# A change to a kernel

A Trainium2 kernel in raw Bass. Each change is traced through the code before it is run; then its result is given, and at the end why.

## The inputs

From the reference program:

~~~python
kernel_name = 'mk_xattn_seq_d1_seqx_r2_f32fa6'
~~~

The reference program's inputs, by name, type and shape:

~~~text
x: float32 [2, 2048, 640]
ctx_768: float32 [2, 128, 384]
L0_xattn_Wq: float32 [640, 640]
L0_xattn_Wk: float32 [384, 640]
L0_xattn_Wv: float32 [384, 640]
L0_xattn_Wq_ca: float32 [4, 640]
L0_xattn_Wk_ca: float32 [384, 640]
L0_xattn_Wv_ca: float32 [384, 640]
L0_xattn_Wout: float32 [640, 640]
L0_xattn_b_out: float32 [640]
~~~

## The kernel

This version passes the check below. Parts that the changes do not touch are left out, as marked.

~~~python
import numpy as np
import concourse.bass as bass
from concourse import mybir
from contextlib import ExitStack
F32, F32R = mybir.dt.float32, mybir.dt.float32r
ALU, ACT, AX = mybir.AluOpType, mybir.ActivationFunctionType, mybir.AxisListType
P = 128
B, S, H = 2, 2048, 640
NH, D = 8, 80
CAD = 384
NT = 4
NK = P - NT
SCALE = float(D) ** -0.5
TILES = S // P
KT = H // P
CT = CAD // P
SETS, R = 2, 4
# ... lines 18 to 20 left out
HALF = H // 2
CHUNKS = TILES // 2
ES = 2 * R
# ... lines 24 to 33 stand in the diff
    return [(i, c) for i in range(TILES)
# ... lines 35 to 40 stand in the diff
            return ctx.enter_context(nc.sbuf_tensor(name, shape, dt))
        def sem(name):
            return ctx.enter_context(nc.semaphore(name))
        ident = sb("ident", [P, P])
        one = sb("one", [P, 1])
# ... lines 46 to 53 stand in the diff
        xin = sb("xin", [P, 2, H])
        xb = sb("xb", [P, 4, R, D + 1])
# ... lines 56 to 62 left out
        with nc.sbuf_tensor("gk", [P, 4, P], F32R) as gk:
            pass
        p2x = sb("p2x", [P, TILES, NH, NT])
        with nc.sbuf_tensor("s2", [P, CT * NH, NT], F32) as s2, nc.sbuf_tensor("e2", [P, CT * NH, NT], F32) as e2:
# ... lines 67 to 73 stand in the diff
        r2 = sb("r2", [P, CT * NH])
        p2 = sb("p2", [P, CT, NH * NT])
        with nc.sbuf_tensor("ex", [P, TILES, NH, NK], F32) as ex:
# ... lines 77 to 106 stand in the diff
        def scores_of(u):
            return PS[:, 4 + 2 * u:6 + 2 * u, :]
# ... lines 109 to 111 left out
        def e_half(half):
            return half[:, 0:ES * CAD].rearrange("p (r n) -> p r n", r=ES)
        def xb_half(half):
# ... lines 115 to 122 stand in the diff
            return raws[:, :, n, half * R // 2:(half + 1) * R // 2, :]
        def nsum_of(h):
# ... lines 125 to 138 stand in the diff
        kv_ps, kv_made = sem("kv_ps"), sem("kv_made")
        raw_ps, raw_made_a, raw_made_d = sem("raw_ps"), sem("raw_made_a"), sem("raw_made_d")
        mmh_made, mml_made, mmg_hi, mmg_made, wk2_made = sem("mmh_made"), sem("mml_made"), sem("mmg_hi"), sem("mmg_made"), sem("wk2_made")
        x_in = [sem("x_in0"), sem("x_in1")]
        xT_ps, xTh_made, xTl_made = sem("xT_ps"), sem("xTh_made"), sem("xTl_made")
# ... lines 144 to 150 stand in the diff
        xh_made, xl_made, ehi_made, elo_made, elo3_made = (sem("xh_made"), sem("xl_made"), sem("ehi_made"), sem("elo_made"),
                                                           sem("elo3_made"))
        rows_zero, aTs_zero = sem("rows_zero"), sem("aTs_zero")
        kept, reload_in, aTm_zero, aTm_ps, aTm_made = (sem("kept"), sem("reload_in"), sem("aTm_zero"), sem("aTm_ps"),
# ... lines 155 to 157 left out
        gk_made, sT_ps, e_made, pv_done, eh3_made = sem("gk_made"), sem("sT_ps"), sem("e_made"), sem("pv_done"), sem("eh3_made")
# ... lines 159 to 161 left out
        probs_made, pT_ps, pTh_made, pTl_made = sem("probs_made"), sem("pT_ps"), sem("pTh_made"), sem("pTl_made")
        out_ps, res_made = sem("out_ps"), sem("res_made")
        stored = [sem("stored0"), sem("stored1")]
        block = ctx.enter_context(nc.Block())
        x_rows = x.rearrange("b s n -> (b s) n")
# ... lines 167 to 184 stand in the diff
            load_x(0, 1, 1)
            for j in range(KT):
# ... lines 187 to 194 stand in the diff
                    for u in range(2):
                        sp.wait_ge(xT_ps, i + (b * TILES + u - 1))
                        load_x(b, i + u, u)
                for s in range(SETS):
# ... lines 199 to 205 left out
                    with sp.Fori(1, TILES // 4) as nkt:
                        kt = nkt * 4
                        for k in range(4):
                            sp.wait_ge(xl_made, kt + (b * 2 * TILES + s * TILES + k - 3))
                            load_xb(kt + k, k)
# ... lines 211 to 219 stand in the diff
                def store_and_load(steps):
                    with steps as ni:
# ... lines 222 to 232 left out
                for u in range(2):
                    store(TILES - 2 + u, u)
                    if b + 1 < B:
                        load_x(b + 1, u, u)
            for u in range(2):
                sp.wait_ge(stored[u], 16 + B * TILES // 2 * 16)
            sp.wait_ge(kept, KT * 16)
        @block.gpsimd
        def _(pool):
            nc.gpsimd.memset(one[:, :], 1.0).then_inc(ident0, 1)
            nc.gpsimd.memset(ident[:, :], 0.0).then_inc(ident0, 1)
# ... lines 244 to 247 left out
            nc.gpsimd.affine_select(out=headmask[:, :, :], in_=headmask[:, :, :], compare_op=ALU.is_ge, fill=0.0, base=0,
                                    pattern=[[P, KT], [-D, NH]], channel_multiplier=1).then_inc(ident0, 1)
# ... lines 250 to 258 stand in the diff
                base = (CAD - 1) * P * i - (S - 1) * P * c
# ... lines 260 to 262 left out
            for n, (i, c) in enumerate(pairs):
                base = (CAD - 1) * P * i - (S - 1) * P * c
# ... lines 265 to 270 stand in the diff
                                            one[:, 0:1].broadcast_to([P, P]), ALU.mult).then_inc(gk_made, 1)
# ... lines 272 to 295 left out
                for s in range(SETS):
# ... lines 297 to 310 left out
                    with pool.Fori(1, TILES // 4 - 1) as nkt:
                        kt = nkt * 4
                        for k in range(4):
# ... lines 314 to 319 stand in the diff
                    nc.gpsimd.tensor_tensor(probs[:, u, :, 0:NK], ex[:, bass.ds(i, 1)].rearrange("p a h k -> p (a h) k"),
                                            rinv[:, bass.ds(i, 1), :].rearrange("p a h -> p (a h)").unsqueeze(2)
# ... lines 322 to 334 left out
        def _(act):
# ... lines 336 to 342 left out
            with act.Fori(0, B) as b:
# ... lines 344 to 357 left out
                def soft(i, u):
                    act.wait_ge(negmax_made, b * TILES + i + 1)
                    for h in range(NH):
                        last = nc.scalar.activation(
                            ex[:, bass.ds(i, 1), h, :].rearrange("p a k -> p (a k)"),
                            scores_of(u)[:, h // R, (h % R) * NK:(h % R + 1) * NK], ACT.Exp,
                            bias=negmax[:, u, h:h + 1], scale=SCALE, accum_out=sums[:, u, h:h + 1])
                    last.then_inc(exp_made, 1)
# ... lines 366 to 386 left out
                with act.Fori(1, TILES // 2 - 1) as ni:
                    i = ni * 2
                    for u in range(2):
                        xT(i + (u + 2), u)
                        soft(i + u, u)
# ... lines 392 to 402 stand in the diff
                    act.wait_ge(xb_in[k], b * 128 + (kt - k) * 4 + 16)
                    nc.scalar.activation(xb_half(mm_hi)[:, k, :], xb[:, k].rearrange("p r d -> p (r d)"), ACT.Copy)\
# ... lines 405 to 414 left out
                def key_exps(kt, k, next_x=True, sums_of=None):
                    for r in range(R):
# ... lines 417 to 420 left out
                        if sums_of is not None and r == (2, 0)[k]:
# ... lines 422 to 429 stand in the diff
                        key_exps(at + k, k, sums_of=(0 if s and k < 2 else None))
# ... lines 431 to 438 left out
                def hT(c):
# ... lines 440 to 483 stand in the diff
            nc.vector.memset(gs[:, :, :, 16:18], 1.0).then_inc(gs_set, 1)
# ... lines 485 to 496 stand in the diff
            with dve.Fori(0, B) as b:
# ... lines 498 to 502 left out
                def mm_low(n):
                    dve.wait_ge(mmh_made, b * KT * SETS + n + 1)
                    nc.vector.tensor_tensor(mm(mm_lo)[:, n // 2, n % 2, 0:SW].rearrange("p (r k) -> p r k", r=R), raw[:, n, :, 0:NK],
                                            mm(mm_hi)[:, n // 2, n % 2, 0:SW].bitcast(F32).rearrange("p (r k) -> p r k", r=R),
                                            ALU.subtract).then_inc(mml_made, 1)
                def gs_half(u, s, lo):
# ... lines 509 to 523 stand in the diff
                        nc.vector.tensor_copy(gs_half(u, s, 0).bitcast(F32R), g_rep(u, s)).then_inc(gs_hi, 1)
                    dve.wait_ge(gs_hi, b * 2 * TILES + i * 2 + 2)
# ... lines 526 to 534 stand in the diff
                def inv(i, u):
                    dve.wait_ge(exp_made, b * TILES + i + 1)
                    nc.vector.reciprocal(rinv[:, bass.ds(i, 1), :].rearrange("p a h -> p (a h)"), sums[:, u, :]).then_inc(rinv_made, 1)
# ... lines 538 to 552 left out
                dve.wait_ge(caT_made, 1)
                dve.wait_ge(gs_set, 4)
# ... lines 555 to 561 stand in the diff
                dve.wait_ge(as_hi, (b + 1) * CT)
                for c in range(CT):
                    nc.vector.tensor_tensor(as_half(c, 1).bitcast(F32R), ca(c), as_half(c, 0), ALU.subtract).then_inc(as_made, 1)
# ... lines 565 to 576 left out
                        inv(i + (u - 1), u)
# ... lines 578 to 589 stand in the diff
                nc.vector.tensor_reduce(mraw[:, :, :].rearrange("p c h -> p (c h)"), mpart[:, :, :].rearrange("p k n -> p n k"),
# ... lines 591 to 630 left out
                def value_rows(c):
                    at = (0, 2, 0)[c]
                    ps = PS[:, at:at + 2, 0:R * (D + 1)].rearrange("p s (r d) -> p s r d", r=R)
                    dve.wait_ge(nT_ps, b * CT + c + 1)
                    nc.vector.reciprocal(rl[:, c, :].rearrange("p (s r) -> p s r", s=SETS), ps[:, :, :, D]).then_inc(rl_made, 1)
                    dve.wait_ge(rl_made, b * CT + c + 1)
                    for s in range(SETS):
# ... lines 638 to 649 stand in the diff
                dve.wait_ge(m2_made, b + 1)
                nc.vector.tensor_tensor(s2[:, :, :], sc2, m2[:, :].unsqueeze(2).broadcast_to([P, CT * NH, NT]), ALU.subtract).then_inc(s2_made, 1)
# ... lines 652 to 655 left out
# ... lines 656 to 692 stand in the diff
            last.then_inc(wca_ps, 1)
            pe.wait_ge(wca_made, 1)
            for h in range(NH):
# ... lines 696 to 699 left out
# ... lines 700 to 727 stand in the diff
                for r in range(R):
                    h = (n % 2) * R + r
# ... lines 730 to 736 stand in the diff
                def xT(i, u, first=False):
                    pe.wait_ge(x_in[u], b * TILES * 16 + (i - u) * 8 + 16)
# ... lines 739 to 805 left out
                with pe.Fori(1, TILES // 2 - 1) as ni:
                    i = ni * 2 + 1
                    for u in range(2):
# ... lines 809 to 830 stand in the diff
                    for c in range(CT):
# ... lines 832 to 887 left out
                def values_T(c):
                    pe.wait_ge(hs1_made, b * CT + c + 1)
                    for j in range(KT):
# ... lines 891 to 911 stand in the diff
                    for j in range(KT):
# ... lines 913 to 925 stand in the diff
                for n, (i, c) in enumerate(pairs):
                    last = mul(PS[:, p2x_bank(i), i * 32:(i + 1) * 32], sel[:, n, :], p2[:, c, :],
                               start=(n == 0 or pairs[n - 1][0] != i), stop=(n + 1 == len(pairs) or pairs[n + 1][0] != i))
                    if n + 1 == len(pairs) or (i, pairs[n + 1][0]) == (1, 2):
# ... lines 930 to 961 stand in the diff
# ... lines 962 to 973 left out
~~~

## The check

Each version is built for the chip and then run in the instruction-level simulator with its race detector on. The run must end, and the outputs must be finite and agree with the reference within bounds. A version can fail by a data race, a semaphore race, a deadlock, NaN or inf, wrong values, a read of memory that it has not written, or a refusal by the build. The simulator fills memory that was never written with NaN and refuses most reads of bytes that still belong to an earlier tile.

## Change 1, to the kernel above

~~~diff
--- before.py
+++ after.py
@@ -24,10 +24,14 @@
 AHEAD = 6
 UNITS = CT * NH // 2
 HALVES = (range(UNITS // 2), range(UNITS // 2, UNITS))
-VW_ORDER = [14, 15] + list(range(14))
+GROUPS = TILES // 2
+G2 = 2 * P
 RAW_AT = 2 * -(-KT * SETS * R * P // (2 * NH * NK))
-RELOADS = 16 * (1 + KT)
+RELOADS = 16 * KT
 MXB = CHUNKS * UNITS
+def head_pieces():
+    return [[(h, max(h * D, j * P) - j * P, min((h + 1) * D, (j + 1) * P) - j * P) for h in range(NH)
+             if h * D < (j + 1) * P and (h + 1) * D > j * P] for j in range(KT)]
 def gather_pairs():
     index = np.linspace(0, CAD - 1, S).astype(np.int64)
     assert (index == (np.arange(S) * (CAD - 1)) // (S - 1)).all()
@@ -35,6 +39,9 @@
             for c in range(index[i * P] // P, index[i * P + P - 1] // P + 1)]
 def build(nc, x, ctx_in, wq, wk, wv, wqca, wkca, wvca, wout, bout, out):
     pairs = gather_pairs()
+    pieces = head_pieces()
+    first_piece = [sum(len(pieces[k]) for k in range(j)) for j in range(KT + 1)]
+    NP = first_piece[KT]
     ctx = ExitStack()
     with ctx:
         def sb(name, shape, dt=F32):
@@ -46,8 +53,12 @@
         headmask = sb("headmask", [P, KT, NH])
         wca = sb("wca", [P, KT, NH, NT])
         sel = sb("sel", [P, len(pairs), P])
-        vT = sb("vT", [P, NH, P])
-        wh = sb("wh", [P, NH, H])
+        with nc.sbuf_tensor("wh", [P, NH, H], F32) as wh:
+            pass
+        wo_hi = sb("wo_hi", [P, KT, H], F32R)
+        with nc.sbuf_tensor("wo_in", [P, KT, H], F32) as wo_in:
+            pass
+        wo_lo = sb("wo_lo", [P, KT, H], F32R)
         mm_hi = sb("mm_hi", [P, KT * SETS * BANK], F32R)
         mm_lo = sb("mm_lo", [P, KT * SETS * BANK], F32R)
         wk2 = sb("wk2", [P, KT, NH, NT])
@@ -67,7 +78,7 @@
             pass
         mpart = sb("mpart", [P, CHUNKS, CT * NH])
         mraw = sb("mraw", [P, CT, NH])
-        caT = sb("caT", [P, B, CT, NT])
+        caT = sb("caT", [P, CT, B, NT])
         rl = sb("rl", [P, CT, NH])
         m2 = sb("m2", [P, CT * NH])
         l2 = sb("l2", [P, CT * NH])
@@ -77,30 +88,33 @@
             pass
         with (nc.sbuf_tensor("wq_in", [P, KT, H], F32) as wq_in, nc.sbuf_tensor("wkv_in", [P, 4, CT, H], F32) as wkv_in,
               nc.sbuf_tensor("ctx_tok", [P, B, CAD], F32) as ctx_tok, nc.sbuf_tensor("ctxT", [P, CT, B, P], F32) as ctxT,
-              nc.sbuf_tensor("ones_row", [1, P], F32) as ones_row, nc.sbuf_tensor("wqca_in", [NT, H], F32) as wqca_in):
+              nc.sbuf_tensor("v_tok", [P, B, H], F32) as v_tok, nc.sbuf_tensor("v_ca", [B * NT, H], F32) as v_ca,
+              nc.sbuf_tensor("wqca_in", [NT, H], F32) as wqca_in):
             pass
         with nc.sbuf_tensor("raws", [P, B, KT * SETS, R, P], F32) as raws:
             raw, raw_next = raws[:, 0], raws[:, 1]
         reserve_ex = sb("reserve_ex", [P, TILES * NH * NK])
-        with nc.sbuf_tensor("hs1", [P, CT, NH, D], F32) as hs1:
+        with (nc.sbuf_tensor("res", [P, 2, H], F32) as res, nc.sbuf_tensor("v_in", [P, H], F32) as v_in,
+              nc.sbuf_tensor("bias", [P, H], F32) as bias):
             pass
         xT_hi = sb("xT_hi", [P, 2, KT, P], F32R)
         xT_lo = sb("xT_lo", [P, 2, KT, P], F32R)
-        with nc.sbuf_tensor("kT", [P, NH, B, P], F32) as kT, nc.sbuf_tensor("vT_next", [D, NH, P], F32) as vT_next:
+        with nc.sbuf_tensor("kT", [P, NH, B, P], F32) as kT:
             pass
         with nc.sbuf_tensor("gT", [P, SETS, S], F32R) as gT:
             with nc.sbuf_tensor("aTm", [P, R, CAD], F32R) as aTm:
                 pass
             with nc.sbuf_tensor("e", [P, ES, CAD], F32) as e:
                 pass
+            with nc.sbuf_tensor("hs1", [P, CT, NH, D], F32) as hs1:
+                pass
         with nc.sbuf_tensor("ns0", [D + 1, R, CAD], F32) as ns0, nc.sbuf_tensor("ns1", [D + 1, R, CAD], F32) as ns1:
             pass
         with nc.sbuf_tensor("hs1T", [P, CT, KT, P], F32) as hs1T:
             pass
         probs = sb("probs", [P, 2, NH, P])
-        pT_hi = sb("pT_hi", [P, 2, NH, P], F32R)
-        pT_lo = sb("pT_lo", [P, 2, NH, P], F32R)
-        res = sb("res", [P, 2, H])
+        pT_hi = sb("pT_hi", [P, NH, 2, P], F32R)
+        pT_lo = sb("pT_lo", [P, NH, 2, P], F32R)
         PS = ctx.enter_context(nc.psum_tensor("PS", [P, 8, BANK], F32))
         def flat(first, banks=2):
             return PS[:, first:first + banks, :].rearrange("p b n -> p (b n)")
@@ -115,8 +129,10 @@
             return half[:, ES * CAD:ES * CAD + 4 * R * (D + 1)].rearrange("p (k n) -> p k n", k=4)
         def mm(half):
             return half[:, :].rearrange("p (k s n) -> p k s n", k=KT, s=SETS)
-        def vw(half):
-            return half[:, :].rearrange("p (h f n) -> p h f n", h=NH, f=2)
+        def vp(half):
+            return half[:, 0:NP * P].rearrange("p (k n) -> p k n", k=NP)
+        def oT(half):
+            return half[:, NP * P:NP * P + KT * G2].rearrange("p (j n) -> p j n", j=KT)
         def raw_ps_of(n, half):
             return PS[:, 2 * (n % 4) + half, :].rearrange("p (r b k) -> p b r k", r=R // 2, b=B)
         def raw_to(n, half):
@@ -125,14 +141,12 @@
             return (ns0, ns1)[h // R][:, h % R, :]
         def p2x_bank(i):
             return 2 if i < 2 else 5
-        def vw_bank(n):
-            return (4 if VW_ORDER.index(n) < 2 else 6) + n % 2
         raw_kept = nc.dram_tensor("raw_kept", (P, KT * SETS, R, P), F32, kind="Internal").ap()
-        vT_kept = nc.dram_tensor("vT_kept", (D, NH, P), F32, kind="Internal").ap()
+        v_kept = nc.dram_tensor("v_kept", (B, P, H), F32, kind="Internal").ap()
         sel_made, mask_made, gs_set = sem("sel_made"), sem("mask_made"), sem("gs_set")
         ident0, ident_made = sem("ident0"), sem("ident_made")
         wca_ps, wca_made = sem("wca_ps"), sem("wca_made")
-        ctx_in_s, wkv_in_s, wq_in_s, wout_in_s = sem("ctx_loaded"), [sem("wk_loaded"), sem("wv_loaded")], [sem("wq_loaded0"), sem("wq_loaded1")], sem("wout_loaded")
+        wkv_in_s, wq_in_s, wout_in_s = [sem("wk_loaded"), sem("wv_loaded")], [sem("wq_loaded0"), sem("wq_loaded1")], sem("wout_loaded")
         caT_made = sem("caT_made")
         ctxT_ps, ctxT_made, as_hi, as_made = sem("ctxT_ps"), sem("ctxT_made"), sem("as_hi"), sem("as_made")
         wqT_ps, wqT_made = sem("wqT_ps"), sem("wqT_made")
@@ -144,7 +158,10 @@
         sc_ps, top_made, negmax_made, exp_made = sem("sc_ps"), sem("top_made"), sem("negmax_made"), sem("exp_made")
         gs_hi, gs_made, gT_ps, gT_made = sem("gs_hi"), sem("gs_made"), sem("gT_ps"), sem("gT_made")
         rinv_made = sem("rinv_made")
-        vw_ps, vwh_made, vwl_made = sem("vw_ps"), sem("vwh_made"), sem("vwl_made")
+        v_ps, v_made, v_saved, v_loaded, bias_in = sem("v_ps"), sem("v_made"), sem("v_saved"), sem("v_loaded"), sem("bias_in")
+        wo_hi_made, wo_made, vp_zero, vph_made, vpl_made = (sem("wo_hi_made"), sem("wo_made"), sem("vp_zero"), sem("vph_made"),
+                                                            sem("vpl_made"))
+        oT_ps, oTh_made, oTl_made, xbias = sem("oT_ps"), sem("oTh_made"), sem("oTl_made"), sem("xbias")
         aT_ps, aT_made = sem("aT_ps"), sem("aT_made")
         mx_ps, mx_made, asm_hi, asm_made = sem("mx_ps"), sem("mx_made"), sem("asm_hi"), sem("asm_made")
         xb_in = [sem(f"xb_in{k}") for k in range(4)]
@@ -167,18 +184,14 @@
         out_rows = out.rearrange("b s n -> (b s) n")
         @block.sync
         def _(sp):
-            sp.dma_start(wqca_in[:, :], wqca).then_inc(stored[0], 16)
+            for f in range(2):
+                sp.dma_start(wqca_in[:, f * HALF:(f + 1) * HALF], wqca[:, f * HALF:(f + 1) * HALF]).then_inc(stored[f], 16)
             for f in range(2):
                 sp.dma_start(wq_in[:, :, f * HALF:(f + 1) * HALF], wq[:, f * HALF:(f + 1) * HALF].rearrange("(j p) n -> p j n", p=P))\
                     .then_inc(wq_in_s[f], 16)
-            sp.dma_start(ctx_tok[:, :, :], ctx_in.rearrange("b t n -> t b n")).then_inc(ctx_in_s, 16)
+            sp.dma_start(ctx_tok[:, :, :], ctx_in.rearrange("b t n -> t b n")).then_inc(reload_in, 16)
             for w, ready in ((wk, 0), (wkca, 1), (wv, 2), (wvca, 3)):
                 sp.dma_start(wkv_in[:, ready], w.rearrange("(c p) n -> p c n", p=P)).then_inc(wkv_in_s[ready // 2], 16)
-            sp.wait_ge(mask_made, 3)
-            sp.wait_ge(rows_zero, 3)
-            sp.dma_start(vT[D:D + 1, 0, :], ones_row[:, :]).then_inc(stored[1], 16)
-            sp.wait_ge(kv_made, 2 * NH)
-            sp.dma_start(vT_kept, vT_next[:, :, :]).then_inc(reload_in, 16)
             def load_x(b, i, u):
                 sp.dma_start(xin[:, u, :], x_rows[bass.ds(i * P + b * S, P), :]).then_inc(x_in[u], 16)
             load_x(0, 0, 0)
@@ -187,8 +200,11 @@
                 sp.wait_ge(raw_made_a, (j + 1) * SETS)
                 sp.wait_ge(raw_made_d, (j + 1) * SETS)
                 sp.dma_start(raw_kept[:, j * SETS:(j + 1) * SETS], raw_next[:, j * SETS:(j + 1) * SETS]).then_inc(kept, 16)
-            sp.dma_start(wh[0:D, :, :], wout.rearrange("(h d) n -> d h n", d=D)).then_inc(wout_in_s, 16)
-            sp.dma_start(wh[D:D + 1, 0, :], bout.rearrange("(a n) -> a n", a=1)).then_inc(wout_in_s, 16)
+            sp.dma_start(wo_in[:, :, :], wout.rearrange("(j p) n -> p j n", p=P)).then_inc(wout_in_s, 16)
+            sp.wait_ge(v_made, 3)
+            sp.dma_start(v_kept[:, 0:NK].rearrange("b k n -> k b n"), v_tok[0:NK, :, :]).then_inc(v_saved, 16)
+            for b in range(B):
+                sp.dma_start(v_kept[b, NK:P], v_ca[b * NT:(b + 1) * NT, :]).then_inc(v_saved, 16)
             for b in range(B):
                 with sp.Fori(1, TILES // 2) as ni:
                     i = ni * 2
@@ -211,9 +227,10 @@
                 sp.wait_ge(xT_ps, (b + 1) * TILES)
                 load_x(b, 0, 0)
                 load_x(b, 1, 1)
-                if b + 1 < B:
-                    sp.wait_ge(vw_ps, (b + 1) * 2 * NH)
-                    sp.dma_start(vT[0:D], vT_kept).then_inc(reload_in, 16)
+                sp.wait_ge(sc_ps, (b + 1) * TILES)
+                sp.wait_ge(v_saved, 48)
+                sp.dma_start(v_in[:, :], v_kept[b]).then_inc(v_loaded, 16)
+                sp.dma_start(bias[:, :], bout.partition_broadcast(P)).then_inc(bias_in, 16)
                 def store(i, u):
                     sp.wait_ge(res_made, i + (b * TILES + 2))
                     sp.dma_start(out_rows[bass.ds(i * P + b * S, P), :], res[:, u, :]).then_inc(stored[u], 16)
@@ -250,9 +267,6 @@
             pool.wait_ge(ident0, 4)
             nc.gpsimd.affine_select(out=headmask[:, :, :], in_=headmask[:, :, :], compare_op=ALU.is_gt, fill=0.0, base=D,
                                     pattern=[[-P, KT], [D, NH]], channel_multiplier=-1).then_inc(mask_made, 1)
-            nc.gpsimd.memset(ones_row[:, :], 1.0).then_inc(mask_made, 1)
-            pool.wait_ge(mask_made, 2)
-            nc.gpsimd.memset(ones_row[:, NK:P], 0.0).then_inc(mask_made, 1)
             nc.gpsimd.memset(sel[:, :, :], 1.0).then_inc(sel_made, 1)
             pool.wait_ge(sel_made, 1)
             for n, (i, c) in enumerate(pairs):
@@ -265,6 +279,12 @@
                 nc.gpsimd.affine_select(out=sel[:, n, :], in_=sel[:, n, :], compare_op=ALU.is_gt, fill=0.0,
                                         base=(S - 1) - base, pattern=[[-(CAD - 1), P]],
                                         channel_multiplier=S - 1).then_inc(sel_made, 1)
+            pool.wait_ge(wout_in_s, 16)
+            for j in range(KT):
+                nc.gpsimd.tensor_tensor(wo_hi[:, j, :], wo_in[:, j, :], one[:, 0:1].broadcast_to([P, H]), ALU.mult).then_inc(wo_hi_made, 1)
+            for j in range(KT):
+                pool.wait_ge(wo_hi_made, j + 1)
+                nc.gpsimd.tensor_tensor(wo_lo[:, j, :], wo_in[:, j, :], wo_hi[:, j, :].bitcast(F32), ALU.subtract).then_inc(wo_made, 1)
             with pool.Fori(0, B) as b:
                 def key_stack(s, kt, k):
                     nc.gpsimd.tensor_tensor(gk[:, k, :], gT[:, s, bass.ds(kt * P, P)].bitcast(F32),
@@ -314,6 +334,15 @@
                             step(kt, k)
                     for k in range(4):
                         step(TILES - 4, k, last=True)
+                pool.wait_ge(pv_done, (b + 1) * 128)
+                for half in (mm_hi, mm_lo):
+                    nc.gpsimd.tensor_tensor(half[:, 0:NP * P], one[:, 0:1].broadcast_to([P, NP * P]), one[:, 0:1].broadcast_to([P, NP * P]),
+                                            ALU.subtract).then_inc(vp_zero, 1)
+                for j in range(KT):
+                    for k, (h, c0, c1) in enumerate(pieces[j]):
+                        pool.wait_ge(vph_made, b * NP + first_piece[j] + k + 1)
+                        nc.gpsimd.tensor_tensor(vp(mm_lo)[:, first_piece[j] + k, c0:c1], v_in[:, j * P + c0:j * P + c1],
+                                                vp(mm_hi)[:, first_piece[j] + k, c0:c1].bitcast(F32), ALU.subtract).then_inc(vpl_made, 1)
                 pool.wait_ge(rinv_made, (b + 1) * TILES)
                 pool.wait_ge(s2_ps, b + 1)
                 def normalise(i, u, p2x_part=None):
@@ -392,11 +421,6 @@
                         g(i + u)
                 soft(TILES - 2, 0)
                 g(TILES - 2)
-                def vw_high(*ns):
-                    for n in ns:
-                        act.wait_ge(vw_ps, b * 2 * NH + VW_ORDER.index(n) + 1)
-                        nc.scalar.activation(vw(mm_hi)[:, n // 2, n % 2, :], PS[:, vw_bank(n), 0:HALF], ACT.Copy).then_inc(vwh_made, 1)
-                vw_high(14, 15)
                 g(TILES - 1)
                 soft(TILES - 1, 1)
                 def x_high(kt, k):
@@ -422,8 +446,6 @@
                             take_sums(sums_of, (0, 2)[k])
                     nc.scalar.activation(e_half(mm_hi)[:, k % 2 * R + R - 1, :], PS[:, 3 + R, 0:CAD], ACT.Exp, scale=SCALE)\
                         .then_inc(eh3_made, 1)
-                for u in range(2):
-                    act.wait_ge(stored[u], b * TILES // 2 * 16 + 16)
                 for s in range(SETS):
                     at = s * TILES
                     for k in range(4):
@@ -440,44 +462,58 @@
                     act.wait_ge(hT_ps, b * CT + c + 1)
                     nc.scalar.activation(hs1T[:, c].rearrange("p k n -> p (k n)"), flat((4, 2, 4)[c])[:, 0:H],
                                          ACT.Copy).then_inc(hT_made, 1)
-                vw_high(0, 1, 2, 3)
+                def v_high(j):
+                    for k, (h, c0, c1) in enumerate(pieces[j]):
+                        nc.scalar.activation(vp(mm_hi)[:, first_piece[j] + k, c0:c1], v_in[:, j * P + c0:j * P + c1], ACT.Copy)\
+                            .then_inc(vph_made, 1)
+                act.wait_ge(v_loaded, b * 16 + 16)
+                act.wait_ge(vp_zero, b * 2 + 2)
+                v_high(0)
                 hT(0)
-                vw_high(4, 5)
+                v_high(1)
                 hT(1)
-                vw_high(6, 7)
+                v_high(2)
                 hT(2)
-                vw_high(8, 9)
+                v_high(3)
+                v_high(4)
                 act.wait_ge(s2_made, b + 1)
                 nc.scalar.activation(e2[:, :, :], s2[:, :, :], ACT.Exp, scale=SCALE).then_inc(e2_made, 1)
-                vw_high(10, 11)
-                def pT(i, u, ring=True):
+                def pT(i, u, g):
                     act.wait_ge(pT_ps, b * TILES + i + 1)
-                    if ring:
-                        act.wait_ge(out_ps, b * TILES + i + (-1))
-                    nc.scalar.activation(pT_hi[:, u].rearrange("p h n -> p (h n)"), flat(2 * u), ACT.Copy).then_inc(pTh_made, 1)
-                pT(0, 0, False)
-                vw_high(12, 13)
-                pT(1, 1, False)
-                with act.Fori(1, TILES // 2) as ni:
-                    i = ni * 2
-                    for u in range(2):
-                        pT(i + u, u)
+                    act.wait_ge(oT_ps, b * GROUPS * KT + g * KT)
+                    nc.scalar.activation(pT_hi[:, :, u, :], flat(0).rearrange("p (h n) -> p h n", h=NH), ACT.Copy).then_inc(pTh_made, 1)
+                def oT_high(g, first=False):
+                    if not first:
+                        act.wait_ge(out_ps, b * TILES + g * 2)
+                    for j in range(KT):
+                        act.wait_ge(oT_ps, b * GROUPS * KT + g * KT + (j + 1))
+                        nc.scalar.activation(oT(mm_hi)[:, j, :], PS[:, 2 + j % 2, 0:G2], ACT.Copy).then_inc(oTh_made, 1)
+                pT(0, 0, 0)
+                pT(1, 1, 0)
+                oT_high(0, True)
+                pT(2, 0, 1)
+                pT(3, 1, 1)
+                with act.Fori(1, GROUPS - 1) as g:
+                    oT_high(g)
+                    pT(g * 2 + 2, 0, g + 1)
+                    pT(g * 2 + 3, 1, g + 1)
+                oT_high(GROUPS - 1)
         @block.vector
         def _(dve):
             nc.vector.memset(gs[:, :, :, :], 0.0).then_inc(gs_set, 1)
             nc.vector.memset(wh[64:P], 0.0).then_inc(rows_zero, 1)
             dve.wait_ge(wca_ps, 1)
-            dve.wait_ge(mask_made, 3)
+            dve.wait_ge(mask_made, 1)
             for j in range(KT):
                 last = nc.vector.tensor_tensor(wca[:, j], PS[:, 0, j * NT:(j + 1) * NT].unsqueeze(1).broadcast_to([P, NH, NT]),
                                                headmask[:, j, :].unsqueeze(2).broadcast_to([P, NH, NT]), ALU.mult)
             last.then_inc(wca_made, 1)
-            for rows in (kT, vT):
-                nc.vector.memset(rows[64:P], 0.0).then_inc(rows_zero, 1)
+            nc.vector.memset(kT[64:P], 0.0).then_inc(rows_zero, 1)
             nc.vector.memset(as_[:, :, :, :], 0.0).then_inc(gs_set, 1)
             nc.vector.memset(xb[:, :, :, :], 1.0).then_inc(gs_set, 1)
             nc.vector.memset(aTs[:, :, :, :].bitcast(F32), 0.0).then_inc(aTs_zero, 1)
-            nc.vector.memset(res[:, :, :], 0.0).then_inc(res_made, 1)
+            nc.vector.memset(mpart[:, :, :], 0.0).then_inc(res_made, 1)
+            dve.wait_ge(res_made, 1)
             nc.vector.memset(mpart[:, :, :], 0.0).then_inc(mx_made, 1)
             nc.vector.memset(mraw[:, :, :], 0.0).then_inc(mx_made, 1)
             dve.wait_ge(gs_set, 1)
@@ -485,12 +521,15 @@
             dve.wait_ge(ctxT_ps, 1)
             nc.vector.tensor_copy(ctxT[:, :, :, :].rearrange("p c b n -> p (c b n)"), flat(4)[:, 0:B * CAD]).then_inc(ctxT_made, 1)
             dve.wait_ge(ctxT_made, 1)
-            nc.vector.tensor_copy(caT[:, :, :, :], ctxT[:, :, :, NK:P].rearrange("p c b t -> p b c t")).then_inc(caT_made, 1)
+            nc.vector.tensor_copy(caT[:, :, :, :], ctxT[:, :, :, NK:P]).then_inc(caT_made, 1)
             for h in range(NH):
                 dve.wait_ge(kv_ps, h + 1)
-                nc.vector.tensor_copy(kT[0:D, h].rearrange("p b n -> p (b n)"), PS[0:D, 4 + h % 4, 0:B * P])
-                for b, to in enumerate((vT, vT_next)):
-                    nc.vector.tensor_copy(to[0:D, h], PS[0:D, 4 + h % 4, (B + b) * P:(B + b + 1) * P]).then_inc(kv_made, 1)
+                nc.vector.tensor_copy(kT[0:D, h].rearrange("p b n -> p (b n)"), PS[0:D, 4 + h % 4, 0:B * P]).then_inc(kv_made, 1)
+            for b in range(B):
+                dve.wait_ge(v_ps, b + 1)
+                nc.vector.tensor_copy(v_tok[0:NK, b].rearrange("p (f n) -> p f n", f=2), PS[0:NK, 2 * b:2 * b + 2, 0:HALF]).then_inc(v_made, 1)
+            dve.wait_ge(v_ps, B + 1)
+            nc.vector.tensor_copy(v_ca[:, :].rearrange("p (f n) -> p f n", f=2), PS[0:B * NT, 4:6, 0:HALF]).then_inc(v_made, 1)
             for n in range(KT * SETS):
                 dve.wait_ge(raw_ps, n + 1)
                 nc.vector.tensor_copy(raw_to(n, 1), raw_ps_of(n, 1)).then_inc(raw_made_d, 1)
@@ -509,15 +548,14 @@
                     return gs[:, u, s * R:(s + 1) * R, 8 * lo:8 * lo + 8].rearrange("p r (a t) -> p r a t", a=2)
                 def g_rep(u, s):
                     return g_of(u)[:, s].unsqueeze(2).broadcast_to([P, R, 2, NT])
-                def soft(i, u, first=False, between=None):
+                def soft(i, u, first=False):
                     dve.wait_ge(sc_ps, b * TILES + i + 1)
                     def maxima():
                         if not first:
                             dve.wait_ge(exp_made, b * TILES + i + (-1))
                         nc.vector.tensor_reduce(top[:, u, :].rearrange("p (s r) -> p s r", s=SETS), scores_of(u)[:, :, 0:SW].rearrange("p s (r k) -> p s r k", r=R),
                                                 AX.X, ALU.max).then_inc(top_made, 1)
-                    if between is None:
-                        maxima()
+                    maxima()
                     if not first:
                         dve.wait_ge(gT_ps, b * TILES + i + (-1))
                     for s in range(SETS):
@@ -526,9 +564,6 @@
                     for s in range(SETS):
                         last = nc.vector.tensor_tensor(gs_half(u, s, 1).bitcast(F32R), g_rep(u, s), gs_half(u, s, 0), ALU.subtract)
                     last.then_inc(gs_made, 1)
-                    if between is not None:
-                        between()
-                        maxima()
                     dve.wait_ge(top_made, b * TILES + i + 1)
                     dve.wait_ge(gs_made, b * TILES + i + 1)
                     nc.vector.tensor_scalar(negmax[:, u, :], top[:, u, :], -SCALE, None, ALU.mult).then_inc(negmax_made, 1)
@@ -555,7 +590,7 @@
                 def as_half(c, lo):
                     return as_[:, c, :, 0:16].rearrange("p h (a l t) -> p h a l t", a=2, l=2)[:, :, :, lo, :]
                 def ca(c):
-                    return caT[:, bass.ds(b, 1), c, :].rearrange("p a t -> p (a t)").unsqueeze(1).unsqueeze(1)\
+                    return caT[:, c, bass.ds(b, 1), :].rearrange("p a t -> p (a t)").unsqueeze(1).unsqueeze(1)\
                         .broadcast_to([P, NH, 2, NT])
                 for c in range(CT):
                     nc.vector.tensor_copy(as_half(c, 0).bitcast(F32R), ca(c)).then_inc(as_hi, 1)
@@ -578,12 +613,7 @@
                 soft(TILES - 2, 0)
                 units(CHUNKS - 2, range(UNITS))
                 inv(TILES - 2, 0)
-                def vw_low(*ns):
-                    for n in ns:
-                        dve.wait_ge(vwh_made, b * 2 * NH + VW_ORDER.index(n) + 1)
-                        nc.vector.tensor_tensor(vw(mm_lo)[:, n // 2, n % 2, :], PS[:, vw_bank(n), 0:HALF],
-                                                vw(mm_hi)[:, n // 2, n % 2, :].bitcast(F32), ALU.subtract).then_inc(vwl_made, 1)
-                soft(TILES - 1, 1, between=lambda: vw_low(14, 15))
+                soft(TILES - 1, 1)
                 units(CHUNKS - 1, range(UNITS), 4)
                 inv(TILES - 1, 1)
                 dve.wait_ge(mx_made, (b + 1) * MXB + 2)
@@ -638,12 +668,9 @@
                         last = nc.vector.tensor_tensor(hs1[:, c, s * R:(s + 1) * R, :], ps[:, s, :, 0:D],
                                                        rl[:, c, s * R:(s + 1) * R].unsqueeze(2).broadcast_to([P, R, D]), ALU.mult)
                     last.then_inc(hs1_made, 1)
-                vw_low(0, 1)
                 value_rows(0)
                 value_rows(1)
-                vw_low(2, 3)
                 value_rows(2)
-                vw_low(4, 5, 6, 7, 8, 9)
                 dve.wait_ge(s2_ps, b + 1)
                 sc2 = PS[:, 0, 0:CT * NH * NT].rearrange("p (g t) -> p g t", t=NT)
                 nc.vector.tensor_reduce(m2[:, :], sc2, AX.X, ALU.max).then_inc(m2_made, 1)
@@ -656,37 +683,51 @@
                 dve.wait_ge(r2_made, b + 1)
                 nc.vector.tensor_tensor(p2[:, :, :].rearrange("p c (h t) -> p (c h) t", t=NT), e2[:, :, :],
                                         r2[:, :].unsqueeze(2).broadcast_to([P, CT * NH, NT]), ALU.mult).then_inc(p2_made, 1)
-                vw_low(10, 11)
                 def pT(i, u):
                     dve.wait_ge(pTh_made, b * TILES + i + 1)
-                    nc.vector.tensor_tensor(pT_lo[:, u].rearrange("p h n -> p (h n)"), flat(2 * u),
-                                            pT_hi[:, u].bitcast(F32).rearrange("p h n -> p (h n)"), ALU.subtract).then_inc(pTl_made, 1)
+                    nc.vector.tensor_tensor(pT_lo[:, :, u, :], flat(0).rearrange("p (h n) -> p h n", h=NH),
+                                            pT_hi[:, :, u, :].bitcast(F32), ALU.subtract).then_inc(pTl_made, 1)
                 def take_p2x(n, i0, i1):
                     dve.wait_ge(p2x_ps, 2 * b + n + 1)
                     nc.vector.tensor_copy(p2x[:, i0:i1].rearrange("p i h t -> p (i h t)"), PS[:, p2x_bank(i0), i0 * 32:i1 * 32])\
                         .then_inc(p2x_made, 1)
-                take_p2x(0, 0, 2)
+                def oT_low(g):
+                    for j in range(KT):
+                        dve.wait_ge(oTh_made, b * GROUPS * KT + g * KT + (j + 1))
+                        nc.vector.tensor_tensor(oT(mm_lo)[:, j, :], PS[:, 2 + j % 2, 0:G2], oT(mm_hi)[:, j, :].bitcast(F32),
+                                                ALU.subtract).then_inc(oTl_made, 1)
+                def add_bias(i, u):
+                    dve.wait_ge(x_in[u], b * TILES * 16 + (TILES // 2 + 1) * 16 + (i - u) * 8)
+                    nc.vector.tensor_tensor(xin[:, u, :], xin[:, u, :], bias[:, :], ALU.add).then_inc(xbias, 1)
                 def add_x(i, u):
                     dve.wait_ge(out_ps, b * TILES + i + 1)
-                    dve.wait_ge(x_in[u], b * TILES * 16 + (TILES // 2 + 1) * 16 + (i - u) * 8)
+                    dve.wait_ge(xbias, b * TILES + i + 1)
                     dve.wait_ge(stored[u], 16 + b * (TILES // 2) * 16 + (i - u) * 8)
                     nc.vector.tensor_tensor(res[:, u, :].rearrange("p (f n) -> p f n", f=2), PS[:, 4 + 2 * u:6 + 2 * u, 0:HALF],
                                             xin[:, u, :].rearrange("p (f n) -> p f n", f=2), ALU.add).then_inc(res_made, 1)
+                def group(g, last=False):
+                    oT_low(g)
+                    if not last:
+                        pT(g * 2 + 2, 0)
+                    add_bias(g * 2, 0)
+                    add_x(g * 2, 0)
+                    if not last:
+                        pT(g * 2 + 3, 1)
+                    add_bias(g * 2 + 1, 1)
+                    add_x(g * 2 + 1, 1)
+                dve.wait_ge(bias_in, b * 16 + 16)
+                take_p2x(0, 0, 2)
                 pT(0, 0)
                 take_p2x(1, 2, TILES)
-                vw_low(12, 13)
-                with dve.Fori(0, TILES // 2 - 1) as ni:
-                    i = ni * 2
-                    for u in range(2):
-                        pT(i + (u + 1), 1 - u)
-                        add_x(i + u, u)
-                pT(TILES - 1, 1)
-                add_x(TILES - 2, 0)
-                add_x(TILES - 1, 1)
+                pT(1, 1)
+                with dve.Fori(0, GROUPS - 1) as g:
+                    group(g)
+                group(GROUPS - 1, True)
         @block.tensor
         def _(pe):
             mul = nc.tensor.matmul
-            pe.wait_ge(stored[0], 16)
+            for f in range(2):
+                pe.wait_ge(stored[f], 16)
             pe.wait_ge(ident_made, 1)
             for j in range(KT):
                 last = nc.tensor.transpose(PS[:, 0, j * NT:(j + 1) * NT], wqca_in[:, j * P:(j + 1) * P], ident[0:NT, 0:NT])
@@ -700,28 +741,41 @@
                 for j in range(KT):
                     last = nc.tensor.transpose(flat(2 * (h % 2))[0:D, j * P:(j + 1) * P], wq_in[:, j, h * D:(h + 1) * D], ident[:, :])
                 last.then_inc(wqT_ps, 1)
-            pe.wait_ge(ctx_in_s, 16)
+            pe.wait_ge(reload_in, 16)
             for c in range(CT):
                 for b in range(B):
                     last = nc.tensor.transpose(flat(4)[:, (c * B + b) * P:(c * B + b + 1) * P], ctx_tok[:, b, c * P:(c + 1) * P],
                                                ident[:, :])
             last.then_inc(ctxT_ps, 1)
             pe.wait_ge(ctxT_made, 1)
+            pe.wait_ge(wkv_in_s[0], 32)
             for h in range(NH):
                 if h >= 4:
-                    pe.wait_ge(kv_made, 2 * (h - 3))
-                for a in range(2):
-                    pe.wait_ge(wkv_in_s[a], 32)
-                    ps = PS[0:D, 4 + h % 4, a * B * P:(a + 1) * B * P].rearrange("p (b n) -> p b n", b=B)
-                    for w, t0, t1 in ((2 * a, 0, NK), (2 * a + 1, NK, P)):
-                        for c in range(CT):
-                            last = mul(ps[:, :, t0:t1], wkv_in[:, w, c, h * D:(h + 1) * D], ctxT[:, c, :, t0:t1],
-                                       start=(c == 0), stop=(c == CT - 1))
+                    pe.wait_ge(kv_made, h - 3)
+                ps = PS[0:D, 4 + h % 4, 0:B * P].rearrange("p (b n) -> p b n", b=B)
+                for w, t0, t1 in ((0, 0, NK), (1, NK, P)):
+                    for c in range(CT):
+                        last = mul(ps[:, :, t0:t1], wkv_in[:, w, c, h * D:(h + 1) * D], ctxT[:, c, :, t0:t1],
+                                   start=(c == 0), stop=(c == CT - 1))
                 last.then_inc(kv_ps, 1)
+            pe.wait_ge(wkv_in_s[1], 32)
             pe.wait_ge(wqT_made, NH)
+            for b in range(B):
+                for c in range(CT):
+                    for f in range(2):
+                        last = mul(PS[0:NK, 2 * b + f, 0:HALF], ctxT[:, c, b, 0:NK], wkv_in[:, 2, c, f * HALF:(f + 1) * HALF],
+                                   start=(c == 0), stop=(c == CT - 1))
+                last.then_inc(v_ps, 1)
+            pe.wait_ge(kv_made, NH)
+            pe.wait_ge(caT_made, 1)
+            for c in range(CT):
+                for f in range(2):
+                    last = mul(PS[0:B * NT, 4 + f, 0:HALF], caT[:, c].rearrange("p b t -> p (b t)"), wkv_in[:, 3, c, f * HALF:(f + 1) * HALF],
+                               start=(c == 0), stop=(c == CT - 1))
+            last.then_inc(v_ps, 1)
             for n in range(KT * SETS):
-                if n < 2:
-                    pe.wait_ge(kv_made, 2 * R * (n + 1))
+                if n < 3:
+                    pe.wait_ge(v_made, n + 1)
                 if n >= 4:
                     pe.wait_ge(raw_made_a, n - 3)
                     pe.wait_ge(raw_made_d, n - 3)
@@ -730,7 +784,6 @@
                     last = mul(flat(2 * (n % 4))[:, r * B * P:(r + 1) * B * P], wh[:, h, (n // 2) * P:(n // 2 + 1) * P],
                                kT[:, h].rearrange("p b n -> p (b n)"), start=True, stop=True)
                 last.then_inc(raw_ps, 1)
-            pe.wait_ge(stored[1], 16)
             pe.wait_ge(raw_made_a, KT * SETS - 1)
             pe.wait_ge(raw_made_d, KT * SETS - 1)
             with pe.Fori(0, B) as b:
@@ -809,22 +862,10 @@
                         step(i + u, 1 - u, chunk=ni + (-1), pairs=HALVES[u])
                 pe.wait_ge(gT_made, (b + 1) * TILES - 2)
                 step(TILES - 1, 1, next_x=False, chunk=CHUNKS - 2, pairs=range(UNITS), spaced=2)
-                def vw_product(*ns):
-                    for n in ns:
-                        h, f = n // 2, n % 2
-                        if VW_ORDER.index(n) >= 2:
-                            pe.wait_ge(vwl_made, b * 2 * NH + VW_ORDER.index(n) - 1)
-                        mul(PS[:, vw_bank(n), 0:HALF], vT[:, h, :], wh[:, h, f * HALF:(f + 1) * HALF],
-                            start=True, stop=True).then_inc(vw_ps, 1)
-                pe.wait_ge(wout_in_s, 32)
-                pe.wait_ge(reload_in, 16 + b * RELOADS)
                 pe.wait_ge(exp_made, (b + 1) * TILES - 1)
-                vw_product(14, 15)
                 g_stack(TILES - 1, 1)
                 pe.wait_ge(gT_made, (b + 1) * TILES)
                 for p in range(UNITS):
-                    if p == 2:
-                        pe.wait_ge(vwl_made, b * 2 * NH + 2)
                     pair_scores(CHUNKS - 1, p, 4)
                 pe.wait_ge(asm_made, b + 1)
                 for s in range(SETS):
@@ -891,21 +932,16 @@
                         last = nc.tensor.transpose(flat((4, 2, 4)[c])[:, j * P:(j + 1) * P],
                                                    hs1[:, c].rearrange("p h d -> p (h d)")[:, j * P:(j + 1) * P], ident[:, :])
                     last.then_inc(hT_ps, 1)
-                vw_product(0, 1)
                 pe.wait_ge(nsa_made, (b + 1) * R)
                 pe.wait_ge(nsd_made, (b + 1) * R)
                 sums_T(0)
                 sums_T(1)
-                vw_product(2, 3)
                 pe.wait_ge(hs1_made, b * CT + 1)
                 sums_T(2)
                 values_T(0)
-                vw_product(4, 5)
                 values_T(1)
-                vw_product(6, 7)
                 pe.wait_ge(hT_made, b * CT + 1)
                 values_T(2)
-                vw_product(8, 9)
                 pe.wait_ge(wk2_made, b + 1)
                 for c in range(CT):
                     pe.wait_ge(hT_made, b * CT + c + 1)
@@ -913,13 +949,12 @@
                         last = mul(PS[:, 0, c * 32:(c + 1) * 32], hs1T[:, c, j, :], wk2[:, j].rearrange("p h t -> p (h t)"),
                                    start=(j == 0), stop=(j == KT - 1))
                 last.then_inc(s2_ps, 1)
-                vw_product(10, 11)
                 def pT(i, u, first=False):
                     pe.wait_ge(probs_made, b * TILES + i + 1)
                     if not first:
-                        pe.wait_ge(pTl_made, b * TILES + i + (-1))
+                        pe.wait_ge(pTl_made, b * TILES + i)
                     for h in range(NH):
-                        last = nc.tensor.transpose(flat(2 * u)[:, h * P:(h + 1) * P], probs[:, u, h, :], ident[:, :])
+                        last = nc.tensor.transpose(flat(0)[:, h * P:(h + 1) * P], probs[:, u, h, :], ident[:, :])
                     last.then_inc(pT_ps, 1)
                 pe.wait_ge(sel_made, 1 + 2 * len(pairs))
                 pe.wait_ge(p2_made, b + 1)
@@ -930,32 +965,45 @@
                         last.then_inc(p2x_ps, 1)
                     if (i, pairs[min(n + 1, len(pairs) - 1)][0]) == (4, 5):
                         pT(0, 0, True)
-                def output(i, u, first=False):
-                    pe.wait_ge(pTl_made, b * TILES + i + 1)
+                def heads_T(g, first=False):
+                    pe.wait_ge(pTl_made, b * TILES + g * 2 + 2)
+                    for j in range(KT):
+                        if not (first and j < 2):
+                            pe.wait_ge(oTl_made, b * GROUPS * KT + g * KT + (j - 1))
+                        for n, (vv, pp) in enumerate(((mm_hi, pT_hi), (mm_lo, pT_hi), (mm_hi, pT_lo))):
+                            for k, (h, c0, c1) in enumerate(pieces[j]):
+                                last = mul(PS[:, 2 + j % 2, 0:G2], vp(vv)[:, first_piece[j] + k, :],
+                                           pp[:, h].rearrange("p u n -> p (u n)"),
+                                           start=(n == 0 and k == 0), stop=(n == 2 and k + 1 == len(pieces[j])))
+                        last.then_inc(oT_ps, 1)
+                def output(g, u, first=False):
                     if not first:
-                        pe.wait_ge(res_made, 1 + b * TILES + i + (-1))
-                    for h in range(NH):
-                        if first and i == 0:
-                            pe.wait_ge(vwl_made, b * 2 * NH + max(VW_ORDER.index(2 * k + 1) + 1 for k in range(h + 1)))
-                        for n, (l, rr) in enumerate(((pT_hi, mm_hi), (pT_hi, mm_lo), (pT_lo, mm_hi))):
+                        pe.wait_ge(res_made, 1 + b * TILES + g * 2 + (u - 1))
+                    for j in range(KT):
+                        pe.wait_ge(oTl_made, b * GROUPS * KT + g * KT + (j + 1))
+                        for n, (l, rr) in enumerate(((mm_hi, wo_hi), (mm_hi, wo_lo), (mm_lo, wo_hi))):
                             for f in range(2):
-                                last = mul(PS[:, 4 + 2 * u + f, 0:HALF], l[:, u, h, :], vw(rr)[:, h, f, :],
-                                           start=(h == 0 and n == 0), stop=(h == NH - 1 and n == 2))
+                                last = mul(PS[:, 4 + 2 * u + f, 0:HALF], oT(l)[:, j, u * P:(u + 1) * P], rr[:, j, f * HALF:(f + 1) * HALF],
+                                           start=(j == 0 and n == 0), stop=(j == KT - 1 and n == 2))
                     last.then_inc(out_ps, 1)
-                vw_product(12, 13)
                 pe.wait_ge(p2x_made, 2 * b + 2)
-                pT(1, 1, True)
+                pT(1, 1)
+                pe.wait_ge(vpl_made, (b + 1) * NP)
+                heads_T(0, True)
+                pT(2, 0)
+                pe.wait_ge(wo_made, KT)
                 output(0, 0, True)
-                pT(2, 0)
-                output(1, 1, True)
-                with pe.Fori(1, TILES // 2 - 1) as ni:
-                    i = ni * 2
-                    for u in range(2):
-                        pT(i + (u + 1), 1 - u)
-                        output(i + u, u)
-                pT(TILES - 1, 1)
-                output(TILES - 2, 0)
-                output(TILES - 1, 1)
+                pT(3, 1)
+                output(0, 1, True)
+                with pe.Fori(1, GROUPS - 1) as g:
+                    heads_T(g)
+                    pT(g * 2 + 2, 0)
+                    output(g, 0)
+                    pT(g * 2 + 3, 1)
+                    output(g, 1)
+                heads_T(GROUPS - 1)
+                output(GROUPS - 1, 0)
+                output(GROUPS - 1, 1)
 _INS = ['x', 'ctx_768', 'L0_xattn_Wq', 'L0_xattn_Wk', 'L0_xattn_Wv', 'L0_xattn_Wq_ca', 'L0_xattn_Wk_ca', 'L0_xattn_Wv_ca',
         'L0_xattn_Wout', 'L0_xattn_b_out']
 def kernel(**inputs):
~~~

### Trace

1. Hunks in order.
   - Constants: `RELOADS` becomes 16*KT; `head_pieces`, `GROUPS`, `G2` are added.
   - SBUF: `vT` is removed. `wh` becomes temporary under `wo_hi`/`wo_in`, and `wo_lo` lies over `wo_in`. `caT` is reordered. `v_tok` and `v_ca` enter the `ex` region. `res`, `v_in`, `bias` go under `xT_hi`/`xT_lo`. `hs1` goes behind `gT`. `pT_*` become head-major.
   - Views `vp` and `oT` lie over `mm_hi`/`mm_lo`; `v_kept` is in DRAM.
   - Semaphores: `ctx_in_s` and the `vw_*` ones go; `v_*`, `bias_in`, `wo_*`, `vp*`, `oT*`, `xbias` come.
   - SP: split `wqca` load, `v_kept` saves, `v_in` and `bias` loads. Pool: weight split, `vp` zeroing and low parts.
   - ACT: `v_high`, `oT_high`; the `stored[u]` wait is removed. DVE: `v_tok`/`v_ca` copies, `oT_low`, `add_bias`. PE: v products, `heads_T`, a new `output`; the `stored[1]` wait is removed.

2. Pieces: with D=80 and 128 columns, the five tiles hold 2, 3, 2, 3, 2 pieces, so NP=12. `vp` takes 0..1536 and `oT` 1536..2816 of 5120 elements. Both fit. Unfilled columns are zeroed by Pool after `pv_done`, and ACT waits `vp_zero` b*2+2 before filling.

3. Weights: `wh` spans bytes 0..20480, `wo_hi` 0..12800, `wo_in` and `wo_lo` 12800..25600. Does the `wo_in` load hit `wh` while PE reads it? SP has passed `raw_made_a`/`raw_made_d` at KT*SETS, which follow the last raw products, so no. `wo_lo` over `wo_in` is element for element at the same address, one tile j at a time.

4. Setup products: v for b uses banks 2b and 2b+1, after `wqT_made` NH. `v_ca` uses 4 and 5 after `kv_made` NH, now one increment per head. Raw n=0,1,2 waits `v_made` 1,2,3 for banks 0-1, 2-3, 4-5; n=3 uses 6-7, already released. `caT` as [c, b, t] gives v_ca row b*NT+t, matching `v_ca[b * NT:(b + 1) * NT]`. `rows_zero` now totals 2; the printed wait for 3 is gone, and the ACT setup lines are left out.

5. Output loop. `heads_T(0)` puts j=0..4 in banks 2,3,2,3,2; j=2 waits `oTl_made` 1. For g=1, j=0 the wait is only 4, while bank 2 was last used by j=4 (value 5). Is that short? `output(0, 0)` already waited for 5 on the same queue, so it closes.
   - PE runs heads 0, pT 2, output, pT 3, output. DVE runs oT_low, pT 2, add_x, pT 3, add_x. ACT runs oT_high, pT 2, pT 3. pT(2) needs `pTl_made` 2 and pT(3) needs 3, and both arrive.
   - The middle trip g=3 waits `pTl_made` 8 before reading tiles 6 and 7. The last, g=7, waits 16. No cycle appears.
   - ACT and DVE read each oT bank in turn through `oTh_made`, so they do not collide there.

6. `vpl_made` needs ACT through `v_high(4)`, which comes after `hT(2)`. Pool normalises only after that, and PE asks for probs later still. No instruction ahead of `hT(2)` needs Pool's probs, so this is not a deadlock.

7. `hs1` lies at gT+16384, over `e` and `pT_lo`. Its writes follow the value sums, and PE transposes it before any pT. The peak there is 16384+12288=28672 bytes, under the old 29696; the base grows by 1024 (25600 against 24576). No space fault.

8. `ex` region. `wq_in` 12800, `wkv_in` 30720, `ctx_tok` 3072 and `ctxT` 3072 put `v_tok` at 49664..54784 and `v_ca` at 54784..57344. One tile of `ex` is 8*124*4=3968 bytes; tile 12 is 47616..51584, tile 13 reaches 55552, tile 14 reaches 59520. So ACT's `soft(12)`, `soft(13)` and `soft(14)` in batch 0 write over `v_tok` and `v_ca`. The DMA `sp.dma_start(v_kept[:, 0:NK]..., v_tok[0:NK, :, :]).then_inc(v_saved, 16)` reads those bytes.
   What holds ACT back? The only wait on `v_saved` is `sp.wait_ge(v_saved, 48)` on SP, after all scores of batch 0. ACT's soft waits `negmax_made`, a chain from `sc_ps` and `x_in`. That shows that x loads issued later on SP have landed, not that this save finished. The Trainium skill (DMA: Bandwidth & Descriptors) says completion is not FIFO per issuing engine and that only the DMA's own full count shows it is done. `v_saved` is new, so a left-out unchanged line cannot wait on it. The pair is unordered.

9. `res` lies exactly over `xT_hi`: 5120 bytes each, from the same base. At the end of batch 0, `store(TILES - 2 + u, u)` reads `res[:, u]`, then `load_x(b + 1, u, u)` is issued. In batch 1 the high half of x goes to `xT_hi[:, u]` after PE's transpose, which waits `x_in[u]`. Does a wait on `stored[u]` stand between? DVE waits it only in `add_x`, much later. ACT's one printed wait, `act.wait_ge(stored[u], b * TILES // 2 * 16 + 16)`, is deleted, and it stood at the key phase anyway. In the old layout it protected the tail of `e`, up to 28672, against `res` from 24576, although x loads behind those stores had landed. The new overlap gets no such wait in the added lines; the left-out lines at the start of ACT's batch are unseen. A second unordered pair is likely.

10. `v_in` and `bias` over `xT_lo`: loads wait `sc_ps` (b+1)*TILES, and PE's last scores have read `xT_lo` by then. `add_bias` waits `x_in` and the load of `bias`, and `add_x` waits `xbias`. Closed.

11. Weighing: the arithmetic, counts and banks hold. In practice the save would finish long before tile 12, so values would look right. The ordering is missing on every schedule, though, and the race detector looks for exactly that. The first met is the `v_tok` save against `ex` tile 12 in batch 0, then the `res` stores against `xT_hi` in batch 1. The remaining doubt is whether the detector treats one queue's DMAs as completing in order. The forecast is a data race.

Verdict before the run: it fails with a data race (chance of passing: 36 in 100).

### Result

The version passed the check.

## Why change 1 passed

A near version read memory that it had not written, or went out of bounds:

~~~text
RuntimeError: Attempt to read data for psum tensor PS (id: 1) accessed memory that's partially uninitialized
~~~

From that version to this one (the hunks that bear on the fault; 8 others are left out):

~~~diff
--- before.py
+++ after.py
@@ -526,5 +528,5 @@
             for b in range(B):
                 dve.wait_ge(v_ps, b + 1)
-                nc.vector.tensor_copy(v_tok[:, b].rearrange("p (f n) -> p f n", f=2), PS[:, 2 * b:2 * b + 2, 0:HALF]).then_inc(v_made, 1)
+                nc.vector.tensor_copy(v_tok[0:NK, b].rearrange("p (f n) -> p f n", f=2), PS[0:NK, 2 * b:2 * b + 2, 0:HALF]).then_inc(v_made, 1)
             dve.wait_ge(v_ps, B + 1)
             nc.vector.tensor_copy(v_ca[:, :].rearrange("p (f n) -> p f n", f=2), PS[0:B * NT, 4:6, 0:HALF]).then_inc(v_made, 1)
~~~

The new v product fills only 124 of 128 PSUM rows: `mul(PS[0:NK, 2 * b + f, 0:HALF], ...)`. Its copy is cut to the same rows on both sides, `v_tok[0:NK, b]` from `PS[0:NK, 2 * b:2 * b + 2, 0:HALF]`. The save reads only `v_tok[0:NK, :, :]`.

The near version copied `PS[:, 2 * b:2 * b + 2, 0:HALF]`. Earlier printed writes to banks 0-3 are the `wqT` transposes, on `[0:D]`, that is 80 rows, and the `wqca` transposes, on the few first columns of bank 0. Rows 124 to 127 were otherwise never written, so its message about a partially uninitialised read of `PS` fits. It names no instruction, but this is the only PSUM operand that differs in the printed hunk. The deciding rule, written before read, comes from the message.

The ordering that looked weakest also holds. The x loads from tile 2 on follow the `v_kept` saves on SP and span 128 partitions, so k = 16. The DMA page says the semaphore increment lands only after every earlier write from that SDMA engine. `pe.wait_ge(x_in[u], b * TILES * 16 + (i - u) * 8 + 16)` asks for 112 at tile 12, all seven even loads. The scores, and ACT's write into `ex`, come after that.

On a chip. No chip run of this version is shown, and a pass in the simulator leaves that open.

The trace in hindsight. Step 8 was wrong. It rested on "completion is not FIFO per issuing engine" and on the DMA's own full count, and assumed that a later load proves nothing about the save. The page's counterexample is a later k = 1 DMA; here the later x load has k = 16 and its full count covers all engines, including those of the 124-row save (k = 4) and the four-row saves.

Step 9 falls the same way: `load_x(b + 1, u, u)` is issued after `store(TILES - 2 + u, u)`, and its wait, 272 on `x_in[0]` for batch 1, precedes the transpose and the write to `xT_hi`. The passing version has neither of the two races that the trace named.

Step 4 checked banks and counts of the v products but never set the rows written, `0:NK`, beside the rows copied. That was the place to close.

To carry over. When a matmul writes fewer than 128 partitions, compare its row range with that of the copy out of PSUM. Before calling a buffer reuse after a DMA unordered, look for a later waited DMA of the same queue and work out its k: full count at k = 16 covers earlier writes on all engines.
